# A change to a kernel

A Trainium2 kernel in raw Bass. Each change is traced through the code before it is run; then its result is given, and at the end why.

## The inputs

From the reference program:

~~~python
kernel_name = 'mk_macaron_d2_jaxref_r4_5e682b'
~~~

The reference program's inputs, by name, type and shape:

~~~text
L0_attn_x: float32 [2, 1024, 512]
L0_attn_Wq: float32 [512, 512]
L0_attn_bq: float32 [512]
L0_attn_Wk: float32 [128, 512]
L0_attn_bk: float32 [128]
L0_attn_Wv: float32 [128, 512]
L0_attn_bv: float32 [128]
L0_attn_Wo: float32 [512, 512]
L0_attn_bo: float32 [512]
L0_ffn_gate_w: float32 [512, 1536]
L0_ffn_up_w: float32 [512, 1536]
L0_ffn_down_w: float32 [1536, 512]
L0_ffn_gate_scale: float32 [1536]
L0_ffn_up_scale: float32 [1536]
L0_ffn_down_scale: float32 [512]
L1_attn_w_attn: float32 [512, 1536]
L1_attn_w_proj: float32 [512, 512]
L1_ffn_w_gate: float32 [2048, 512]
L1_ffn_w_up: float32 [2048, 512]
L1_ffn_w_down: float32 [512, 2048]
~~~

## The kernel

This version passes the check below. Parts that the changes do not touch are left out, as marked.

~~~python
from collections import defaultdict
from contextlib import ExitStack
import numpy as np
import concourse.bass as bass
from concourse import mybir
F32 = mybir.dt.float32
F32R = mybir.dt.float32r
F16 = mybir.dt.float16
BF16 = mybir.dt.bfloat16
FP8 = mybir.dt.float8e4
ALU = mybir.AluOpType
ACT = mybir.ActivationFunctionType
AX = mybir.AxisListType
P = 128
BATCH, SEQ, D = 2, 1024, 512
TOK = BATCH * SEQ
NT = TOK // P
ST = SEQ // P
KT = D // P
CH = 512
NC = TOK // CH
CT = CH // P
HEADS, HD = 16, 32
HPG = P // HD
KV0 = 4
VW = HD + 1
HALF = P // 2
# ... lines 28 to 47 left out
STACK = 3 * HD
HEADS_ALL, GROUPS_ALL = BATCH * HEADS, BATCH * HPG
UNITS = HPG * ST
def is_ffn(s):
    return STAGES[s][0] == "f"
def names_of_group(s, g):
    return "qk" if g % HPG == 0 or STAGES[s] == "a1" else "q"
class Beside:
    def __init__(self, plan):
        self.plan, self.waiting, self.running = plan, [], []
    def tick(self, starts=1):
        for job in list(self.running):
            self.advance(job)
        for _ in range(min(starts, len(self.waiting))):
            self.start(self.waiting.pop(0))
    def start(self, job):
        self.running.append(job)
        self.advance(job)
    def advance(self, job):
        self.plan += job.pop(0)
        if not job:
            self.running = [j for j in self.running if j is not job]
    def busy(self, job):
        return any(j is job for j in self.waiting + self.running)
    def finish(self, job):
        while self.busy(job):
# ... lines 74 to 77 left out
def make_plan():
# ... lines 79 to 81 left out
    def norm(s, c):
        jobs = [[[("ln_stats", s, c * CT + i)], [("ln_norm", s, c * CT + i)],
                 [("ln_tp", s, c * CT + i), ("ln_lo", s, c * CT + i)]] for i in range(CT)]
        last_norm[s, c] = jobs[-1]
        norms.waiting += jobs
    def split(*piece):
        return [[("w_in", *piece)], [("w_split", *piece)]]
    def rounded(*piece):
        return [[("w_in", *piece)], [("q8", *piece)], [("q_a", *piece)], [("q_b", *piece)],
                [("w_keep", *piece)]]
    def again(*piece):
        return [[("w_back", *piece)]]
    def ffn_weights(s, g, names):
        kind = STAGES[s]
        job = split if kind == "f1" else rounded if s == 0 else again
        jobs = [job(s, n, g, i) for n in names for i in range(KT * WIDE[kind] // D)]
# ... lines 98 to 105 left out
    def ffn(s):
        kind = STAGES[s]
        groups, mts = GROUPS[kind], MTS[kind]
        plan.append(("begin", s))
# ... lines 110 to 115 left out
        def down(g, c):
            weights.finish(last_weight[s, g, "down"])
            for i in range(CT):
# ... lines 119 to 144 left out
                tick(mts - 1)
                if pending:
                    down(*pending)
                pending = (g, c)
        down(*pending)
        weights.flush()
    def attention(s):
        grouped = STAGES[s] == "a0"
        norms.flush()
        plan.append(("begin", s))
        plan.append(("v_ones", s))
        plan.append(("k_ones", s))
        v_weights = Beside(plan)
        v_weights.waiting += [split(s, "v", 0, k) for k in range(1 if grouped else KT)]
        def group_jobs(g):
            return [[[("piece", s, g, n, i)], [("piece_out", s, g, n, i)]]
                    for i in range(4) for n in names_of_group(s, g)]
        def row_unit(u):
            n, i = divmod(u, ST)
            if n < HEADS_ALL:
                plan.append(("row", s, n, (u - AHEAD) % ST))
                if i == ST - 1:
                    side.start([[], [], [("m_tp", s, n)], [("m_lo", s, n)]])
        def values(b):
            if grouped:
                return [[[("v_chunk", s, b, c)], [("v_turn", s, b, c)], [("v_out", s, b, c)]]
                        for c in range(2)]
            return [[[("v_tile", s, b, t)], [("v_out", s, b, t)]] for t in range(ST)]
        first = Beside(plan)
        first.waiting += group_jobs(0)
        while first.waiting or first.running:
            first.tick()
            v_weights.tick()
        v_weights.flush()
        for j in range(HPG):
            for n in "qk":
                plan.append(("stack", s, 0, n, j))
        side = Beside(plan)
        side.waiting += values(0)
        tiles, wait = len(side.waiting), 2
        for u in range(-wait, AHEAD):
            side.tick((u + wait) * tiles // (AHEAD + wait)
                      - (u + wait - 1) * tiles // (AHEAD + wait))
            if u >= 0:
                row_unit(u)
        side.flush()
        beside = defaultdict(list)
        def put(jobs, first, step):
            for k, job in enumerate(jobs):
                beside[first + step * k].append(job)
        for g in range(GROUPS_ALL):
            at, b = g * UNITS, g // HPG
            if g + 1 < GROUPS_ALL:
                put(group_jobs(g + 1), at + 2 * ((g + 1) % HPG == 0), 2)
            if g + 2 < GROUPS_ALL:
                put(group_weights(s, g + 2), at + 20, 2)
            put([split(s, "o", g, 0)], at + 23, 0)
            if g % HPG == 2:
                c = 0 if b else 2
                last_norm.update({(s + b, c): [], (s + b, c + 1): []})
                put([[[("ln_stats", s + b, t)], [], [("ln_norm", s + b, t)], [],
                      [("ln_tp", s + b, t)], [("ln_lo", s + b, t)]]
                     for t in range(c * CT, (c + 2) * CT)], at + 15, 3)
            if grouped and g % HPG == 0:
                put([[[("bias_x", s, b, t)]] for t in range(ST)], at + 1, 1)
        last = (GROUPS_ALL - 1) * UNITS
        jobs = first_weights(s + 1)
        put(jobs, last + 2, (UNITS - 4) // len(jobs))
        if grouped:
            put(values(1), HEADS * ST + (PV_LAG + 1) // 2 * 2 - 7, 3)
        else:
            put(values(1), HEADS * ST + (PV_LAG + 1) // 2 * 2 - 8, 1)
        behind = []
        def times_v(n, jt):
            plan.append(("pv", s, n, jt))
            if jt == ST - 1:
# ... lines 221 to 227 stand in the diff
            n, i = divmod(u, ST)
            g, at = divmod(u, UNITS)
            side.tick(0)
            row_unit(u + AHEAD)
            for z in range(1 if SEQ - i * P <= CH else 2):
                plan.append(("key", s, n, i, z))
            plan.append(("e_mask", s, n, i))
            behind.append((n, i))
            if len(behind) > PV_LAG and i % 2 == 1:
                times_v(*behind.pop(0))
                times_v(*behind.pop(0))
            for job in beside.pop(u, []):
                side.start(job)
            if g + 1 < GROUPS_ALL:
                for j, when in enumerate((17, 18, 24, 31)):
                    if at == when:
                        for m in names_of_group(s, g + 1):
                            plan.append(("stack", s, g + 1, m, j))
        for unit in behind:
            times_v(*unit)
        side.flush()
    plan += [("x_in", t) for t in range(CT)]
    norm(0, 0)
    norm(0, 1)
    weights.waiting += first_weights(0) + ffn_weights(0, 0, ("down",))
    for first, last in ((CT, 2 * CT), (2 * CT, 3 * CT), (3 * CT, NT)):
        norms.tick()
        weights.tick()
        plan += [("x_in", t) for t in range(first, last)]
    while weights.busy(last_weight[0, 0, "up"]):
        norms.tick()
        weights.tick()
    for s in range(len(STAGES)):
        (ffn if is_ffn(s) else attention)(s)
    return plan
RAISED = {
    "ln_stats": ("ln_bn", "ln_mv", "ln_ve", "ln_rs", "ln_sh"), "ln_norm": ("ln_nm",),
    "ln_tp": ("ln_tp", "ln_hi"), "ln_lo": ("ln_lo",),
    "w_split": ("w_hi", "w_lo"), "q8": ("q_half", "q_low"),
    "q_a": ("q_up", "q_down", "q_big"), "q_b": ("q_nan", "q_over", "q_out"),
    "gu": ("gate", "up", "silu", "prod", "a_hi"), "a_lo": ("a_lo",),
    "k_ones": ("k_ones",), "v_ones": ("v_ones",),
    "piece": ("proj",), "v_tile": ("v_mm",), "v_chunk": ("v_mm", "v_bias"), "v_turn": ("v_tp",),
    "v_out": ("v_out",), "bias_x": ("x_pool",),
    "row": ("s_q", "row_max"), "m_tp": ("m_tp", "m_hi"), "m_lo": ("m_lo",),
    "key": ("s_k", "exp"), "e_mask": ("e_mask",), "pv": ("pv",), "take": ("y_take",),
    "y_rec": ("y_rec",), "y_mul": ("y_mul",), "y_hi": ("y_hi",), "y_lo": ("y_lo",), "oproj": ("o_proj", "x_add"),
}
def raised(step):
    kind = step[0]
    if kind == "down":
        return ("down", "dso", "x_pool") if STAGES[step[1]] == "f0" else ("down", "x_add")
    if kind == "piece_out":
        return ("rope", "qk_hi", "qk_lo") if STAGES[step[1]] == "a0" else ("qk_hi", "qk_lo")
    return RAISED.get(kind, ())
class Order:
    def __init__(self, plan):
        counts, kinds = defaultdict(int), defaultdict(int)
        self.value, self.place, self.names = {}, {}, set()
        for step in plan:
            for name in raised(step):
                counts[name] += 1
                self.value[name, step] = counts[name]
                self.names.add(name)
            self.place[step] = kinds[step[0]]
            kinds[step[0]] += 1
    def at(self, name, *step):
        return self.value[name, step]
    def nth(self, *step):
        return self.place[step]
BANKS = 8
EMPTIED_BY = {"piece": "piece_out", "v_tile": "v_out", "v_turn": "v_out", "m_tp": "m_lo",
              "ln_tp": "ln_lo"}
def banks_wanted(step):
    kind = step[0]
    if kind == "gu":
        return 2
    if kind == "row":
        return 1 + ((step[-1] + 1) * P > CH)
    if kind == "pv":
        return int(step[-1] == 0)
    return int(kind in ("key", "down", "ln_tp", "piece", "v_tile", "v_chunk", "v_turn", "m_tp",
                        "oproj"))
def bank_turns(plan):
    at = {step: now for now, step in enumerate(plan)}
    banks, earlier, used, empty = {}, {}, {}, [-1] * BANKS
    for now, step in enumerate(plan):
# ... lines 315 to 317 left out
        first = min(range(BANKS - width + 1), key=lambda i: max(empty[i:i + width]))
# ... lines 319 to 322 left out
        if step[0] == "pv":
            then = at[("take",) + step[1:-1]]
# ... lines 325 to 329 left out
def strip_turns(plan, size):
    place, before, at = {}, {}, defaultdict(int)
    held = defaultdict(list)
    for step in plan:
        if step[0] != "key" or step[4] > 0:
            continue
        unit = step[1:4]
        key = step[1]
        width = SEQ - unit[2] * P
        begin = at[key] if at[key] + width <= size else 0
        at[key] = end = begin + width
        place[unit] = (begin, end)
        over = [u for u, lo, hi in held[key] if lo < end and hi > begin]
        before[unit] = over[-1] if over else None
        held[key] = [(u, lo, hi) for u, lo, hi in held[key] if not (lo < end and hi > begin)]
        held[key].append((unit, begin, end))
# ... lines 346 to 349 left out
    def wait_ge(self, sem, value):
        if self.met.get(sem.name, 0) < value:
            self.met[sem.name] = value
            self.engine.wait_ge(sem, value)
def build(nc, a, out):
    plan = make_plan()
    order = Order(plan)
    at, nth = order.at, order.nth
    banks, bank_earlier = bank_turns(plan)
    e32_place, e32_before = strip_turns(plan, E32)
    with ExitStack() as ctx:
        def sbuf(scope, name, shape, dt=F32):
            return scope.enter_context(nc.sbuf_tensor(name, shape, dt))
        sem = {n: ctx.enter_context(nc.semaphore(n)) for n in sorted(order.names)}
        const = ctx.enter_context(nc.semaphore("const"))
        x_in = [ctx.enter_context(nc.semaphore(f"x_in{t}")) for t in range(NT)]
        raw_in = [ctx.enter_context(nc.semaphore(f"raw_in{i}")) for i in range(2)]
        stacked = {n: [ctx.enter_context(nc.semaphore(f"{n}_st{j}")) for j in range(HPG)]
                   for n in "qk"}
        rden_out = ctx.enter_context(nc.semaphore("rden_out"))
        inverse = nc.dram_tensor("inverse", (HPG, SEQ), F32, kind="Internal").ap()
        rden_in = ctx.enter_context(nc.semaphore("rden_in"))
        moved = [ctx.enter_context(nc.semaphore(f"moved{i}")) for i in range(2)]
# ... lines 373 to 376 left out
        rounded = nc.dram_tensor("rounded", (3, GROUPS["f0"], PIECES, P, D), F32,
# ... lines 378 to 388 left out
        stats = sbuf(ctx, "stats", [P, CT, 6])
# ... lines 390 to 401 left out
        T = {}
        for s, kind in enumerate(STAGES):
            t = T[s] = {}
            with ExitStack() as sc:
                tag = f"s{s}{kind}"
                if is_ffn(s):
# ... lines 408 to 413 left out
                    t["a"] = [[sbuf(sc, f"{tag}a{b}{p}", [P, mts, CH], F32R) for p in range(2)]
                              for b in range(2)]
                    t["silu"] = [sbuf(sc, f"{tag}silu{i}", [P, CH]) for i in range(2)]
                    t["prod"] = [sbuf(sc, f"{tag}prod{i}", [P, CH]) for i in range(2)]
# ... lines 418 to 424 left out
                else:
                    kv = KV0 if kind == "a0" else HEADS
                    t["kv"] = kv
                    t["v"] = sbuf(sc, f"{tag}v", [P, ST, kv, VW])
                    t["kst"] = sbuf(sc, f"{tag}kst", [P, HPG, SEQ], F32R)
                    t["qst"] = sbuf(sc, f"{tag}qst", [P, HPG, SEQ], F32R)
# ... lines 431 to 437 left out
                    rows = sbuf(sc, f"{tag}rows", [2 * HD, 4, P], F32R)
                    t["mrow"] = [[rows[0:ST, 2 * i + p, :] for p in range(2)] for i in range(2)]
                    t["den"] = rows[HD:2 * HD, 0, :].bitcast(F32)
# ... lines 441 to 449 left out
                    t["ysb"] = [sbuf(sc, f"{tag}ysb{i}", [HALF + VW, CH]) for i in range(2)]
        def h_chunk(s, c):
            if is_ffn(s):
                return [q[:, :, c % 2 * CH:(c % 2 + 1) * CH] for q in (hA, T[s]["hB"])[c // 2]]
            return [q[:, :, c % 2 * CH:(c % 2 + 1) * CH] for q in hA]
        def last_piece(s, g, i):
            return ("piece", s, g, names_of_group(s, g)[-1], i)
        def h_read(s, c):
            if not is_ffn(s) and c >= 2:
                return sem["proj"], at("proj", *last_piece(s, HPG - 1, 2 * (c % 2) + 1))
# ... lines 460 to 467 left out
        def x_done(s, t):
            c, i = divmod(t, CT)
            if s < 0:
                return x_in[t], 16
# ... lines 472 to 476 left out
            return sem["x_add"], at("x_add", "oproj", s, (t // ST + 1) * HPG - 1, t % ST)
        def x_before(s, g, t):
# ... lines 479 to 481 left out
            return sem[name], at(name, "down", s, g - 1, t // CT, t % CT)
        def w_source(s, name, g, i):
            if is_ffn(s):
                return a[name + STAGES[s][1]][g][:, i * D:(i + 1) * D]
            return a[name + STAGES[s][1]][i if name == "v" else g % HPG]
# ... lines 487 to 495 left out
        def w_read(s, name, g, i):
            p = s - 1
            if is_ffn(s):
                if g >= 2:
                    read = [(sem["down"], at("down", "down", s, g - 2, NC - 1, CT - 1))]
# ... lines 501 to 505 left out
                if is_ffn(p):
                    return [(sem["down"], at("down", "down", p, GROUPS[STAGES[p]] - 2, NC - 1,
                                             CT - 1))]
                return [(sem["proj"], at("proj", *last_piece(p, GROUPS_ALL - 1, 3)))]
            if name in "qk":
                if g >= 2:
                    return [(sem["proj"], at("proj", *last_piece(s, g - 2, 3)))]
                read = [(sem["down"], at("down", "down", p, GROUPS[STAGES[p]] - 2, NC - 1,
                                         CT - 1))]
# ... lines 515 to 537 left out
        def y_moved(s, n):
            return moved[n % 2], 64 * (nth("y_move", s, n) // 2 + 1)
        def k_stack(s, n):
            g, j = divmod(n, HPG)
            return ("stack", s, g if STAGES[s] == "a1" else g // HPG * HPG, "k", j)
        def stage_read(s, n, g):
            before = [h for h in range(g) if n in names_of_group(s, h)]
            return [stack_in("stack", s, before[-1], n, j) for j in range(HPG)] if before else []
        raw_steps = [step for step in plan if step[0] == "w_in"]
        q_steps = [step[1:] for step in plan if step[0] == "q8"]
        def q_set_of(piece):
            return T[0]["q_sets"][nth("q8", *piece) % 3]
        def q_before(piece):
            k = nth("q8", *piece)
# ... lines 552 to 563 left out
        def raw_of(step):
            k = nth("w_in", *step)
            return raw[k % 2], raw_in[k % 2], 16 * (k // 2 + 1)
        def read_by(step, k):
            kind = step[0]
            if kind == "pv":
                return sem["y_take"], at("y_take", "take", *step[1:3])
# ... lines 571 to 579 left out
            name = {"gu": "prod", "row": "row_max", "key": "exp", "v_chunk": "v_bias",
# ... lines 581 to 594 left out
        def head_of(s, n):
            g, j = divmod(n % HEADS, HPG)
            return (HPG * j + g, j, j) if STAGES[s] == "a0" else (n % HEADS, j, n % HEADS)
        def v_of(s, jt):
            return jt // CT if STAGES[s] == "a0" else jt
        def halves(ps, width):
            return ps[:, 0:1, 0:width] if width <= CH else ps[:, :, 0:width // 2]
        def key_cols(jt):
            width = SEQ - jt * P
            cols = max(width, 2 * P)
            pieces = 1 if cols <= CH else 2
            return width, cols, pieces, cols // pieces
        scale = float(1.0 / np.sqrt(np.float32(HD)))
# ... lines 608 to 610 left out
        def tensor_program(pe):
# ... lines 612 to 630 left out
            def gu(s, g, c, m):
# ... lines 632 to 635 left out
                on.wait_ge(sem["ln_lo"], at("ln_lo", "ln_lo", s, c * CT + CT - 1))
# ... lines 637 to 652 left out
            def piece(s, g, n, i):
                first, b = 0 if n == "q" else 2, g // HPG
                cols = slice(i * CH // 2, (i + 1) * CH // 2)
                ps = bank_of(("piece", s, g, n, i))
                on.wait_ge(*w_ready(s, n, g))
                on.wait_ge(sem["ln_lo"], at("ln_lo", "ln_lo", s, (2 * b + i // 2) * CT + CT - 1))
                wv = [wmem[:, g % 2, first + p, :].rearrange("p (k m) -> p k m", k=KT)
                      for p in range(2)]
                products(ps[:, 0, 0:CH // 2], [(wv[wp][:, k, :], hA[hp][:, k, cols])
                                               for k in range(KT) for wp, hp in THREE],
                         sem["proj"])
            def v_tile(s, b, t):
                ps = bank_of(("v_tile", s, b, t))
                on.wait_ge(*w_ready(s, "v", 0))
                on.wait_ge(sem["ln_lo"], at("ln_lo", "ln_lo", s, (2 * b + t // CT) * CT + CT - 1))
# ... lines 668 to 670 left out
            def v_chunk(s, b, c):
                ps = bank_of(("v_chunk", s, b, c))
                on.wait_ge(*w_ready(s, "v", 0))
                on.wait_ge(sem["ln_lo"], at("ln_lo", "ln_lo", s, (2 * b + c) * CT + CT - 1))
                wv = [q[:, 0, :].rearrange("p (k m) -> p k m", k=KT) for q in T[s]["vw"]]
                products(ps[:, 0, :], [(wv[wp][:, k, :], hA[hp][:, k, c * CH:(c + 1) * CH])
                                       for k in range(KT) for wp, hp in THREE], sem["v_mm"])
            def v_turn(s, b, c):
# ... lines 679 to 681 left out
                for i in range(CT):
# ... lines 683 to 685 left out
            def row(s, n, i):
                q_st, k_st = T[s]["qst"], T[s]["kst"]
                g, j = divmod(n, HPG)
                width = (i + 1) * P
                cols = max(width, 2 * P)
                pieces = 1 if cols <= CH else 2
                ps = bank_of(("row", s, n, i))
                on.wait_ge(*stack_in("stack", s, g, "q", j))
                on.wait_ge(*stack_in(*k_stack(s, n)))
                pw = cols // pieces
# ... lines 696 to 699 left out
            def m_tp(s, n):
                ps = bank_of(("m_tp", s, n))
                on.wait_ge(sem["row_max"], at("row_max", "row", s, n, LAST_ROW))
                pe.transpose(ps[0:ST, 0, 0:P], T[s]["negmax"][n % 2][:],
                             ident[:]).then_inc(sem["m_tp"], 1)
            def key(s, n, jt, z):
                q_st, k_st = T[s]["qst"], T[s]["kst"]
                j = n % HPG
                width, cols, pieces, pw = key_cols(jt)
                q0 = SEQ - cols
                ps = bank_of(("key", s, n, jt, z))
                on.wait_ge(sem["k_ones"], at("k_ones", "k_ones", s))
                on.wait_ge(m_in[n % 2], 32 * (nth("m_lo", s, n) // 2 + 1))
# ... lines 713 to 715 left out
            def pv(s, n, jt):
                _, _, kv = head_of(s, n)
                v = T[s]["v"]
                begin, end = e32_place[s, n, jt]
                e = T[s]["e32"][:, begin:end].rearrange("p (t c q) -> p t c q", c=2, q=HALF)
# ... lines 721 to 726 left out
                on.wait_ge(sem["exp"], at("exp", "key", s, n, jt, pieces - 1))
                on.wait_ge(sem["e_mask"], at("e_mask", "e_mask", s, n, jt))
                for c in range(2):
                    ins = pe.matmul(psum[c * HALF:c * HALF + VW, bank, jt * HALF:CH],
# ... lines 731 to 733 left out
            def oproj(s, g, t):
                yt, o_w = T[s]["yT"], T[s]["o_w"]
                ps = bank_of(("oproj", s, g, t))
                on.wait_ge(sem["y_lo"], at("y_lo", "y_lo", s, g))
# ... lines 738 to 740 left out
            steps = {"ln_tp": ln_tp, "gu": gu, "down": down, "piece": piece, "v_tile": v_tile,
                     "v_chunk": v_chunk, "v_turn": v_turn, "row": row, "m_tp": m_tp, "key": key,
                     "pv": pv, "oproj": oproj}
            for kind, *where in plan:
                if kind in steps:
                    steps[kind](*where)
        def scalar_program(act):
            on = Waits(act)
            def begin(s):
# ... lines 750 to 760 left out
            def ln_tp(s, t):
                c = t // CT
                first, _ = banks["ln_tp", s, t][0], 0
                src = psum[:, first, :].rearrange("p (k q) -> p k q", k=KT)
                cols = slice(t % CT * P, (t % CT + 1) * P)
# ... lines 766 to 768 left out
                act.activation(h_chunk(s, c)[HI][:, :, cols], src,
# ... lines 770 to 795 left out
                               scale=NAN_SCALE).then_inc(sem["q_big"], 1)
            def gu(s, g, c, m):
                t, k = T[s], nth("gu", s, g, c, m)
                bank = banks["gu", s, g, c, m][0]
                if k >= 2:
                    on.wait_ge(sem["prod"], k - 1)
                on.wait_ge(sem["gate"], at("gate", "gu", s, g, c, m))
                if STAGES[s] == "f0":
                    on.wait_ge(scales_in, 48 * (1 + (s > 0)))
                    mt = g * MTS["f0"] + m
                    act.activation(t["silu"][k % 2][:], psum[:, bank, :], ACT.Silu,
                                   scale=t["gs"][:, mt:mt + 1]).then_inc(sem["silu"], 1)
                else:
                    act.activation(t["silu"][k % 2][:], psum[:, bank, :],
                                   ACT.Silu).then_inc(sem["silu"], 1)
                n = g * NC + c
                if n >= 2:
                    g2, c2 = divmod(n - 2, NC)
                    on.wait_ge(sem["down"], at("down", "down", s, g2, c2, CT - 1))
                on.wait_ge(sem["prod"], at("prod", "gu", s, g, c, m))
                act.activation(t["a"][n % 2][HI][:, m, :], t["prod"][k % 2][:],
                               ACT.Copy).then_inc(sem["a_hi"], 1)
            def piece_out(s, g, n, i):
                cols = slice(i * CH // 2, (i + 1) * CH // 2)
                dst = T[s]["stage"][n][HI][:, cols]
                for free in stage_read(s, n, g):
                    on.wait_ge(*free)
                if STAGES[s] == "a0":
                    buf = tmp_of(("piece_out", s, g, n, i))
                    on.wait_ge(sem["rope"], at("rope", "piece_out", s, g, n, i))
                    act.activation(dst, buf[:, 0:CH // 2], ACT.Copy).then_inc(sem["qk_hi"], 1)
                else:
                    src = psum[:, banks["piece", s, g, n, i][0], 0:CH // 2]
                    on.wait_ge(sem["proj"], at("proj", "piece", s, g, n, i))
                    act.activation(dst, src, ACT.Copy,
                                   scale=scale if n == "q" else 1.0).then_inc(sem["qk_hi"], 1)
            def v_chunk(s, b, c):
                k = tmp_place["v_chunk", s, b, c]
                src = psum[:, banks["v_chunk", s, b, c][0], :]
                on.wait_ge(*tmp_read(k - 2))
                on.wait_ge(bias_in, 6 * 16)
                on.wait_ge(sem["v_mm"], at("v_mm", "v_chunk", s, b, c))
                act.activation(tmp[k % 2][:], src, ACT.Identity,
                               bias=T[s]["bcol"][:, 5:6]).then_inc(sem["v_bias"], 1)
            def v_out(s, b, t):
                kv = T[s]["kv"]
                tiles = slice(t * CT, (t + 1) * CT) if kv == KV0 else slice(t, t + 1)
                fill, name = (("v_turn", s, b, t), "v_tp") if kv == KV0 else \
                    (("v_tile", s, b, t), "v_mm")
                src = psum[:, banks[fill][0], :].rearrange("p (t h d) -> p t h d", h=kv, d=HD)
                if b:
                    on.wait_ge(sem["pv"], at("pv", "pv", s, HEADS - 1, tiles.stop - 1))
                on.wait_ge(sem[name], at(name, *fill))
                act.activation(T[s]["v"][:, tiles, :, 0:HD], src,
                               ACT.Copy).then_inc(sem["v_out"], 1)
            def m_tp(s, n):
                src = psum[0:ST, banks["m_tp", s, n][0], 0:P]
                if n >= 2:
                    on.wait_ge(m_in[n % 2], 32 * (nth("m_lo", s, n) // 2))
                on.wait_ge(sem["m_tp"], at("m_tp", "m_tp", s, n))
                act.activation(T[s]["mrow"][n % 2][HI], src, ACT.Copy).then_inc(sem["m_hi"], 1)
            def key(s, n, jt, z):
                width, cols, pieces, pw = key_cols(jt)
                skip = cols - width
                begin_, _ = e32_place[s, n, jt]
                src = psum[:, banks["key", s, n, jt, z][0], skip:pw]
                before = e32_before[s, n, jt]
                on.wait_ge(const, CONSTS)
                if before:
                    on.wait_ge(sem["pv"], at("pv", "pv", *before))
                on.wait_ge(sem["s_k"], at("s_k", "key", s, n, jt, z))
                act.activation(T[s]["e32"][:, begin_ + z * pw:begin_ + (z + 1) * pw - skip],
                               src, ACT.Exp, bias=p_scale[:]).then_inc(sem["exp"], 1)
            def take(s, n):
                ysb, bank = T[s]["ysb"][n % 2], banks["pv", s, n, 0][0]
                if n >= 2:
                    on.wait_ge(*y_moved(s, n - 2))
# ... lines 873 to 878 stand in the diff
                if g:
                    on.wait_ge(sem["o_proj"], at("o_proj", "oproj", s, g - 1, ST - 1))
                on.wait_ge(sem["y_mul"], at("y_mul", "y_mul", s, g))
# ... lines 882 to 888 stand in the diff
        def vector_program(dve):
            on = Waits(dve)
            def begin(s):
                if s:
                    on.wait_ge(*x_done(s - 1, NT - 1))
                    all_kept(on)
            def ln_stats(s, t):
                on.wait_ge(*x_done(s - 1, t))
                dve.bn_stats(stats[:, t % CT, :], x[:, t, :]).then_inc(sem["ln_bn"], 1)
                on.wait_ge(sem["ln_bn"], at("ln_bn", "ln_stats", s, t))
                dve.bn_aggr(meanvar[:, t, :], stats[:, t % CT, :]).then_inc(sem["ln_mv"], 1)
            def ln_lo(s, t):
                c = t // CT
                src = psum[:, banks["ln_tp", s, t][0], :].rearrange("p (k q) -> p k q", k=KT)
                cols = slice(t % CT * P, (t % CT + 1) * P)
                hi, lo = [q[:, :, cols] for q in h_chunk(s, c)]
                if h_read(s, c):
                    on.wait_ge(*h_read(s, c))
                on.wait_ge(sem["ln_hi"], at("ln_hi", "ln_tp", s, t))
                dve.tensor_tensor(lo, src, hi.bitcast(F32),
                                  ALU.subtract).then_inc(sem["ln_lo"], 1)
            def q8_(*piece):
                buf, landed, value = raw_of(piece)
                m = FP8_TRN_MAX
                if q_before(piece):
                    on.wait_ge(sem["q_nan"], at("q_nan", "q_b", *q_before(piece)))
                on.wait_ge(landed, value)
                dve.tensor_scalar(q_set_of(piece)["low"][:], buf[:], m, -m, ALU.min,
                                  ALU.max, saturate=False).then_inc(sem["q_low"], 1)
            def q_b(*piece):
                q = q_set_of(piece)
                if q_before(piece):
                    on.wait_ge(sem["q_out"], at("q_out", "q_b", *q_before(piece)))
                on.wait_ge(sem["q_low"], at("q_low", "q8", *piece))
                on.wait_ge(sem["q_big"], at("q_big", "q_a", *piece))
                dve.scalar_tensor_tensor(q["base"][:], q["big"][:], 0.0, q["low"][:], ALU.mult,
                                         ALU.add).then_inc(sem["q_nan"], 1)
                on.wait_ge(sem["q_up"], at("q_up", "q_a", *piece))
                on.wait_ge(sem["q_down"], at("q_down", "q_a", *piece))
                dve.tensor_tensor(q["up"][:], q["up"][:], q["down"][:],
                                  ALU.subtract).then_inc(sem["q_over"], 1)
                for free in w_read(*piece):
                    on.wait_ge(*free)
                on.wait_ge(sem["q_nan"], at("q_nan", "q_b", *piece))
                on.wait_ge(sem["q_over"], at("q_over", "q_b", *piece))
                dve.tensor_tensor(w_place(*piece)[0], q["base"][:], q["up"][:],
                                  ALU.add).then_inc(sem["q_out"], 1)
            def gu(s, g, c, m):
                t, k = T[s], nth("gu", s, g, c, m)
                bank = banks["gu", s, g, c, m][1]
                silu, prod = t["silu"][k % 2], t["prod"][k % 2]
                if k >= 2:
                    on.wait_ge(sem["a_lo"], k - 1)
                on.wait_ge(sem["up"], at("up", "gu", s, g, c, m))
                on.wait_ge(sem["silu"], at("silu", "gu", s, g, c, m))
                if STAGES[s] == "f0":
                    on.wait_ge(scales_in, 48 * (1 + (s > 0)))
                    mt = g * MTS["f0"] + m
                    dve.scalar_tensor_tensor(prod[:], psum[:, bank, :], t["us"][:, mt:mt + 1],
                                             silu[:], ALU.mult,
                                             ALU.mult).then_inc(sem["prod"], 1)
                else:
                    dve.tensor_tensor(prod[:], psum[:, bank, :], silu[:],
                                      ALU.mult).then_inc(sem["prod"], 1)
            def a_lo(s, g, c, m):
                t, k, n = T[s], nth("gu", s, g, c, m), g * NC + c
                if n >= 2:
                    g2, c2 = divmod(n - 2, NC)
                    on.wait_ge(sem["down"], at("down", "down", s, g2, c2, CT - 1))
                hi, lo = [q[:, m, :] for q in t["a"][n % 2]]
                on.wait_ge(sem["a_hi"], at("a_hi", "gu", s, g, c, m))
                dve.tensor_tensor(lo, t["prod"][k % 2][:], hi.bitcast(F32),
                                  ALU.subtract).then_inc(sem["a_lo"], 1)
            def down(s, g, c, i):
                step = ("down", s, g, c, i)
                t, tile = T[s], c * CT + i
                src = psum[:, banks[step][0], :]
                if STAGES[s] == "f0":
                    k = nth(*step)
                    before = [b for b in plan_downs[s] if nth(*b) == k - 2]
# ... lines 969 to 980 left out
            def piece_out(s, g, n, i):
                t = T[s]
                step = ("piece_out", s, g, n, i)
                cols = slice(i * CH // 2, (i + 1) * CH // 2)
                src = psum[:, banks["piece", s, g, n, i][0], 0:CH // 2]
                hi, lo = [q[:, cols] for q in t["stage"][n]]
                if STAGES[s] == "a0":
                    k = tmp_place[step]
                    buf = tmp[k % 2]
                    col = t["bcol"][:, g % HPG:g % HPG + 1] if n == "q" else t["bcol"][:, 4:5]
# ... lines 991 to 993 left out
                    dve.scalar_tensor_tensor(buf[:, 0:CH // 2], src, col, t["rope"][n][:, cols],
# ... lines 995 to 998 left out
                    dve.tensor_tensor(lo, buf[:, 0:CH // 2], hi.bitcast(F32),
# ... lines 1000 to 1010 left out
            def row(s, n, i):
                step = ("row", s, n, i)
# ... lines 1013 to 1019 left out
                turn = nth(*step)
                if turn >= 2:
                    on.wait_ge(sem["row_max"], turn - 1)
                dve.tensor_tensor_reduce(
                    T[s]["masked"][turn % 2][:, 0:width].rearrange("p (z w) -> p z w", **bare),
# ... lines 1025 to 1027 left out
            def m_lo(s, n):
                hi, lo = T[s]["mrow"][n % 2]
                on.wait_ge(sem["m_hi"], at("m_hi", "m_tp", s, n))
                if n >= 2:
                    on.wait_ge(m_in[n % 2], 32 * (nth("m_lo", s, n) // 2))
                dve.tensor_tensor(lo, psum[0:ST, banks["m_tp", s, n][0], 0:P],
                                  hi.bitcast(F32), ALU.subtract).then_inc(sem["m_lo"], 1)
            def y_rec(s, g):
                for n in range((g + 1) * HPG - 2, (g + 1) * HPG):
                    on.wait_ge(*y_moved(s, n))
                dve.reciprocal(T[s]["den"], T[s]["den"]).then_inc(sem["y_rec"], 1)
            def y_lo(s, g):
                src = T[s]["y"][:].rearrange("p (c t q) -> p t c q", c=2, q=HALF)
# ... lines 1041 to 1043 left out
                on.wait_ge(sem["y_hi"], at("y_hi", "y_hi", s, g))
                dve.tensor_tensor(lo, src, hi.bitcast(F32),
                                  ALU.subtract).then_inc(sem["y_lo"], 1)
            def oproj(s, g, t):
                tile = g // HPG * ST + t
                src = psum[:, banks["oproj", s, g, t][0], :]
                if STAGES[s] == "a0":
                    on.wait_ge(sem["x_pool"], at("x_pool", "bias_x", s, g // HPG, t))
# ... lines 1052 to 1054 left out
                if g % HPG:
# ... lines 1056 to 1059 left out
            steps = {"begin": begin, "ln_stats": ln_stats, "ln_lo": ln_lo,
                     "q8": q8_, "q_b": q_b, "gu": gu, "a_lo": a_lo, "down": down,
                     "piece_out": piece_out, "row": row, "m_lo": m_lo,
                     "y_rec": y_rec, "y_lo": y_lo, "oproj": oproj}
            for kind, *where in plan:
                if kind in steps:
                    steps[kind](*where)
        def gpsimd_program(pool):
# ... lines 1068 to 1080 left out
            def begin(s):
# ... lines 1082 to 1103 left out
            def down(s, g, c, i):
                if STAGES[s] != "f0":
                    return
                step, tile = ("down", s, g, c, i), c * CT + i
# ... lines 1108 to 1110 left out
                pool.tensor_tensor(x[:, tile, :], x[:, tile, :], T[s]["dso"][nth(*step) % 2][:],
                                   ALU.add).then_inc(sem["x_pool"], 1)
            def v_ones(s):
                pool.memset(T[s]["v"][:, :, :, HD:VW], 1.0).then_inc(sem["v_ones"], 1)
# ... lines 1115 to 1119 left out
            def e_mask(s, n, jt):
                begin, _ = e32_place[s, n, jt]
                block = T[s]["e32"][:, begin:begin + P]
                on.wait_ge(sem["exp"], at("exp", "key", s, n, jt, 0))
                pool.affine_select(out=block, in_=block, compare_op=ALU.is_ge, fill=0.0, base=0,
                                   pattern=[[1, P]],
                                   channel_multiplier=-1).then_inc(sem["e_mask"], 1)
            def bias_x(s, b, t):
                tile = b * ST + t
                on.wait_ge(*x_done(s - 1, tile))
                on.wait_ge(sem["ln_nm"], at("ln_nm", "ln_norm", s, tile))
                on.wait_ge(bias_in, 6 * 16)
                pool.tensor_tensor(x[:, tile, :], x[:, tile, :], T[s]["bo"][:],
                                   ALU.add).then_inc(sem["x_pool"], 1)
            def y_mul(s, g):
                on.wait_ge(rden_in, HPG * 16 * (nth("y_rec", s, g) + 1))
                pool.tensor_tensor(T[s]["y"][:], T[s]["y"][:], T[s]["rden"][:],
                                   ALU.mult).then_inc(sem["y_mul"], 1)
            steps = {"begin": begin, "ln_stats": ln_stats, "w_split": w_split, "y_mul": y_mul,
                     "down": down, "v_ones": v_ones, "k_ones": k_ones, "bias_x": bias_x,
                     "e_mask": e_mask}
            for kind, *where in plan:
                if kind in steps:
                    steps[kind](*where)
        def sync_program(sp):
            on = Waits(sp)
            def begin(s):
                if s:
                    on.wait_ge(*x_done(s - 1, NT - 1))
                    all_kept(on)
                t = T[s]
                if STAGES[s] == "f0":
                    sp.dma_start(t["gs"][:], a["gscale"]).then_inc(scales_in, 16)
                    sp.dma_start(t["us"][:], a["uscale"]).then_inc(scales_in, 16)
                    sp.dma_start(t["ds"][:],
                                 a["dscale"].partition_broadcast(P)).then_inc(scales_in, 16)
                if STAGES[s] == "a0":
                    sp.dma_start(t["rope"]["q"][:], a["rope"][0]).then_inc(bias_in, 16)
                    sp.dma_start(t["rope"]["k"][:], a["rope"][1]).then_inc(bias_in, 16)
                    sp.dma_start(t["bcol"][:, 0:4], a["bq"]).then_inc(bias_in, 16)
                    sp.dma_start(t["bcol"][:, 4:5], a["bk"]).then_inc(bias_in, 16)
                    sp.dma_start(t["bcol"][:, 5:6], a["bv"]).then_inc(bias_in, 16)
                    sp.dma_start(t["bo"][:], a["bo"].partition_broadcast(P)).then_inc(bias_in, 16)
            def x_in_(t):
                sp.dma_start(x[:, t, :], x_rows[t]).then_inc(x_in[t], 16)
            def w_in(*piece):
                buf, landed, _ = raw_of(piece)
                k = nth("w_in", *piece)
                if k >= 2:
                    for free in raw_read(k - 2):
                        on.wait_ge(*free)
                sp.dma_start(buf[:], w_source(*piece)).then_inc(landed, 16)
            def w_keep(s, name, g, i):
                on.wait_ge(sem["q_out"], at("q_out", "q_b", s, name, g, i))
                sp.dma_start(kept_of(name, g, i),
                             w_place(s, name, g, i)[0].bitcast(F32)).then_inc(kept[g], 16)
            def w_back(s, name, g, i):
                for free in w_read(s, name, g, i):
                    on.wait_ge(*free)
                all_kept(on)
                sp.dma_start(w_place(s, name, g, i)[0].bitcast(F32),
                             kept_of(name, g, i)).then_inc(back[name][g % 2], 16)
            def stack(s, g, n, j):
                t = T[s]
                st = t["qst"] if n == "q" else t["kst"]
                order_ = (HI, LO, HI) if n == "q" else (HI, HI, LO)
                on.wait_ge(sem["qk_lo"], at("qk_lo", "piece_out", s, g, n, 3))
                if g > 0:
                    on.wait_ge(sem["s_k"], at("s_k", "key", s, (g - 1) * HPG + j, ST - 1, 0))
                for r, part in enumerate(order_):
                    sp.dma_start(st[r * HD:(r + 1) * HD, j, :].bitcast(F32),
                                 t["stage"][n][part][j * HD:(j + 1) * HD, :].bitcast(F32)
                                 ).then_inc(stacked[n][j], 16)
            def m_lo(s, n):
                t, j = T[s], n % HPG
                ready = (("m_hi", "m_tp"), ("m_lo", "m_lo"))
                for p, (name, kind) in enumerate(ready):
                    dst = t["qst"][STACK + p:STACK + p + 1, j, :].bitcast(F32)
# ... lines 1198 to 1230 stand in the diff
                    steps[kind](*where)
            for t in range(NT):
                on.wait_ge(*x_done(len(STAGES) - 1, t))
                sp.dma_start(out_rows[t], x[:, t, :]).then_inc(stored, 16)
            sp.wait_ge(stored, 16 * NT)
        with nc.Block() as block:
            block.sync(sync_program)
            block.tensor(tensor_program)
            block.scalar(scalar_program)
            block.vector(vector_program)
            block.gpsimd(gpsimd_program)
def rope_table():
    inv = np.float32(10000.0) ** (np.float32(-2.0) * np.arange(HD // 2, dtype=np.float32)
                                  / np.float32(HD))
    theta = np.arange(SEQ, dtype=np.float32)[:, None] * inv[None, :]
    table = np.tile((np.cos(theta) + np.sin(theta)).T, (2 * HPG, 1)).astype(np.float32)
    return np.stack([table / np.sqrt(np.float32(HD)), table]).astype(np.float32)
def layouts(i):
    def gate(w, gw):
        n = w.shape[1] // gw
        return w.reshape(KT, P, n, gw).transpose(2, 1, 0, 3).reshape(n, P, KT * gw)
    def down(w, gw):
        n = w.shape[0] // gw
        return w.reshape(n, gw // P, P, D).transpose(0, 2, 1, 3).reshape(n, P, gw // P * D)
    def cols(w):
        n = w.shape[1] // P
        return w.reshape(KT, P, n, P).transpose(2, 1, 0, 3).reshape(n, P, KT * P)
    def rows(w):
        return w.reshape(KT, P, D)
    def regroup(w):
        return w.reshape(*w.shape[:-1], HPG, HPG, HD).swapaxes(-3, -2).reshape(w.shape)
    wa = i["L1_attn_w_attn"]
    return {
        "x": i["L0_attn_x"].reshape(TOK, D),
        "gate0": gate(i["L0_ffn_gate_w"], 384), "up0": gate(i["L0_ffn_up_w"], 384),
        "down0": down(i["L0_ffn_down_w"], 384),
        "gscale": i["L0_ffn_gate_scale"].reshape(-1, P).T,
        "uscale": i["L0_ffn_up_scale"].reshape(-1, P).T,
        "dscale": i["L0_ffn_down_scale"],
        "gate1": gate(i["L1_ffn_w_gate"].T, 256), "up1": gate(i["L1_ffn_w_up"].T, 256),
        "down1": down(i["L1_ffn_w_down"].T, 256),
        "q0": cols(regroup(i["L0_attn_Wq"].T)), "k0": cols(i["L0_attn_Wk"].T),
        "v0": cols(i["L0_attn_Wv"].T), "o0": rows(regroup(i["L0_attn_Wo"]).T),
        "bq": regroup(i["L0_attn_bq"]).reshape(HPG, P).T, "bk": i["L0_attn_bk"].reshape(P, 1),
        "bv": i["L0_attn_bv"].reshape(P, 1), "bo": i["L0_attn_bo"],
        "q1": cols(wa[:, 0:D]), "k1": cols(wa[:, D:2 * D]), "v1": rows(wa[:, 2 * D:3 * D]),
        "o1": rows(i["L1_attn_w_proj"]),
        "rope": rope_table(),
    }
def kernel(**inputs):
    import concourse.bacc as bacc
    from concourse.bass_utils import run_bass_kernel_spmd
    arrays = {f"in_{n}": np.ascontiguousarray(v) for n, v in
              layouts({n: np.asarray(v) for n, v in inputs.items()}).items()}
    nc = bacc.Bacc("TRN2", target_bir_lowering=False, num_devices=1,
                   dynamic_dma_scratch_size=256)
    aps = {n[3:]: nc.dram_tensor(n, v.shape, F32, kind="ExternalInput").ap() for n, v in arrays.items()}
    out = nc.dram_tensor("out", (TOK, D), F32, kind="ExternalOutput").ap()
    build(nc, aps, out)
    r = run_bass_kernel_spmd(nc, [arrays], core_ids=[0])
    return r.results[0]["out"].reshape(BATCH, SEQ, D)
~~~

## The check

Each version is built for the chip and then run in the instruction-level simulator with its race detector on. The run must end, and the outputs must be finite and agree with the reference within bounds. A version can fail by a data race, a semaphore race, a deadlock, NaN or inf, wrong values, a read of memory that it has not written, or a refusal by the build. The simulator fills memory that was never written with NaN and refuses most reads of bytes that still belong to an earlier tile.

## Change 1, to the kernel above

~~~diff
--- before.py
+++ after.py
@@ -221,7 +221,7 @@
                 job = [[], [("take", s, n)], [("y_move", s, n)]]
                 g, j = divmod(n, HPG)
                 if j == HPG - 1:
-                    job += [[], [], [("y_rec", s, g)], [], [("y_mul", s, g)], [], [("y_hi", s, g)], [("y_lo", s, g)], []]
+                    job += [[], [], [("y_rec", s, g)], [], [("y_back", s, g)], [], [], [("y_mul", s, g)], [], [("y_hi", s, g)], [("y_lo", s, g)], []]
                     job += [[("oproj", s, g, t)] for t in range(ST)]
                 side.start(job)
         for u in range(HEADS_ALL * ST):
@@ -873,6 +873,22 @@
                 on.wait_ge(sem["pv"], at("pv", "pv", s, n, ST - 1))
                 act.activation(ysb[:], psum[0:HALF + VW, bank, :],
                                ACT.Copy).then_inc(sem["y_take"], 1)
+            def y_move(s, n):
+                t, (g, j) = T[s], divmod(n, HPG)
+                rows = slice(j * HD, (j + 1) * HD)
+                on.wait_ge(sem["y_take"], at("y_take", "take", s, n))
+                if g:
+                    on.wait_ge(sem["y_lo"], at("y_lo", "y_lo", s, g - 1))
+                    on.wait_ge(rden_out, 16 * (nth("y_rec", s, g - 1) + 1))
+                for c in range(2):
+                    cols, row = slice(c * CH, (c + 1) * CH), c * HALF
+                    sums = t["ysb"][n % 2]
+                    act.dma_start(t["y"][rows, cols],
+                                 sums[row:row + HD, :]).then_inc(moved[n % 2], 16)
+                    k = (2 * j + c) * CT
+                    act.dma_start(t["den"][k:k + CT, :],
+                                 sums[row + HD:row + VW, :].rearrange("o (a b) -> o a b", b=P)
+                                 ).then_inc(moved[n % 2], 16)
             def y_hi(s, g):
                 src = T[s]["y"][:].rearrange("p (c t q) -> p t c q", c=2, q=HALF)
                 hi = T[s]["yT"][HI][:].rearrange("p t (c q) -> p t c q", c=2)
@@ -882,7 +898,7 @@
                 act.activation(hi, src, ACT.Copy).then_inc(sem["y_hi"], 1)
             steps = {"begin": begin, "ln_tp": ln_tp, "w_split": w_split, "q8": q8_, "q_a": q_a,
                      "gu": gu, "ln_norm": ln_norm, "piece_out": piece_out, "v_chunk": v_chunk, "v_out": v_out, "m_tp": m_tp,
-                     "key": key, "take": take, "y_hi": y_hi}
+                     "key": key, "take": take, "y_move": y_move, "y_hi": y_hi}
             for kind, *where in plan:
                 if kind in steps:
                     steps[kind](*where)
@@ -1198,33 +1214,18 @@
                     on.wait_ge(sem[name], at(name, kind, s, n))
                     sp.dma_start(dst.rearrange("o (i q) -> o i q", q=P),
                                  t["mrow"][n % 2][p].bitcast(F32)).then_inc(m_in[n % 2], 16)
-            def y_move(s, n):
-                t, (g, j) = T[s], divmod(n, HPG)
-                rows = slice(j * HD, (j + 1) * HD)
-                on.wait_ge(sem["y_take"], at("y_take", "take", s, n))
-                if g:
-                    on.wait_ge(sem["y_lo"], at("y_lo", "y_lo", s, g - 1))
-                    on.wait_ge(rden_out, 16 * (nth("y_rec", s, g - 1) + 1))
-                for c in range(2):
-                    cols, row = slice(c * CH, (c + 1) * CH), c * HALF
-                    sums = t["ysb"][n % 2]
-                    sp.dma_start(t["y"][rows, cols],
-                                 sums[row:row + HD, :]).then_inc(moved[n % 2], 16)
-                    k = (2 * j + c) * CT
-                    sp.dma_start(t["den"][k:k + CT, :],
-                                 sums[row + HD:row + VW, :].rearrange("o (a b) -> o a b", b=P)
-                                 ).then_inc(moved[n % 2], 16)
             def y_rec(s, g):
                 t = T[s]
                 on.wait_ge(sem["y_rec"], at("y_rec", "y_rec", s, g))
-                turn = nth("y_rec", s, g) + 1
                 sp.dma_start(inverse[:].rearrange("j (c q) -> (j c) q", q=P),
                              t["den"]).then_inc(rden_out, 16)
-                on.wait_ge(rden_out, 16 * turn)
+            def y_back(s, g):
+                t = T[s]
+                on.wait_ge(rden_out, 16 * (nth("y_rec", s, g) + 1))
                 for j in range(HPG):
                     sp.dma_start(t["rden"][j * HD:(j + 1) * HD, :],
                                  inverse[j].partition_broadcast(HD)).then_inc(rden_in, 16)
-            steps = {"begin": begin, "y_move": y_move, "y_rec": y_rec, "x_in": x_in_, "w_in": w_in, "w_keep": w_keep,
+            steps = {"begin": begin, "y_rec": y_rec, "y_back": y_back, "x_in": x_in_, "w_in": w_in, "w_keep": w_keep,
                      "w_back": w_back, "stack": stack, "m_lo": m_lo}
             for kind, *where in plan:
                 if kind in steps:
~~~

### Trace

1. The diff, hunk by hunk.
 - Plan job: adds `("y_back", s, g)` and extra empty slots, so `y_mul`, `y_hi`, `y_lo` and `oproj` come later. Plan positions only.
 - Scalar program: gains `y_move`, which issues four `act.dma_start` from `ysb` into `y` and `den`, raising `moved`, with waits on `y_take`, `y_lo`, `rden_out`.
 - Scalar `steps`: registers `y_move`.
 - Sync program: drops `y_move`; `y_rec` keeps the DMA of `den` to `inverse`; new `y_back` waits on `rden_out` and fills `rden`, raising `rden_in`. `steps` is updated.

2. Names and counts. `y_back` is not in `RAISED`, so `raised` gives `()`. `nth("y_rec", s, g)` is looked up for a step still in the plan. `y_back` waits for `16 * (nth + 1)`, the same value as the old `turn`. Four loads then give 64 per group, and `y_mul` waits `HPG * 16 * (nth + 1)`, also 64 per group. `moved[n % 2]` still gets 4 x 16 = 64 per head, matching `y_moved`. The counts agree.

3. Legality. The moved DMAs go SBUF to SBUF, plain, with F32 sources. The Trainium skill's DMA page allows plain DMAs from SP or ACT as hardware-generated ones, and issuing them from another engine changes neither bytes nor partitions. Legal.

4. Buffers after the split of `y_rec`/`y_back`. Is `inverse` read before it lands? `on.wait_ge(rden_out, 16 * (nth("y_rec", s, g) + 1))` precedes the loads. Can the next group's `y_rec` overwrite `inverse` while it is read? The next `y_rec` on Vector needs `y_moved` for heads of group g+1, whose `y_move` waits `y_lo` of g, which follows `y_hi`, `y_mul` and the full `rden_in`. Closed. `den` is rewritten only after `rden_out` of g-1, and `y` only after `y_lo` of g-1. Closed by the waits carried along with `y_move`.

5. `y_move` against its new neighbours on Scalar. `take` raises `y_take` on the same engine, earlier in the plan (slot 1 against slot 2), and `y_move` waits on the semaphore value, so the DMA sees finished `ysb` bytes. That wait needs nothing later on Scalar.

6. Another wait, for `g > 0`: `on.wait_ge(sem["y_lo"], at("y_lo", "y_lo", s, g - 1))`. `y_lo` on Vector first does `on.wait_ge(sem["y_hi"], at("y_hi", "y_hi", s, g))`, and `y_hi` is an `act.activation` on Scalar. Does `y_hi(s, g - 1)` stand before `y_move(s, g * HPG)` in Scalar's program? Each program is emitted in plan order, so slot times decide.

7. Slots of the job for the last head of a group, from its start at time 0: 0 empty, 1 `take`, 2 `y_move`, 3 and 4 empty, 5 `y_rec`, 6 empty, 7 `y_back`, 8 and 9 empty, 10 `y_mul`, 11 empty, 12 `y_hi`, 13 `y_lo`, 14 empty, 15 to 22 `oproj`. `start` runs slot 0 at once; each later unit's `side.tick(0)` advances every running job by one slot, so slot k falls k units later.

8. Spacing of the jobs. `times_v` pops two units at each odd `i` once `len(behind) > PV_LAG`. ST = 1024 / 128 = 8, so a head's units leave as pairs (0,1), (2,3), (4,5), (6,7), and `jt == ST - 1` comes once every 8 units. The value of `PV_LAG` is in a line left out, but it shifts all heads alike and leaves the spacing at 8.

9. First trip, s the first attention stage, head 3 (g = 0, j = 3), job start at u0. `y_move(s, 3)` at u0+2 has `g = 0`, so no `y_lo` wait. `y_rec(s, 0)` at u0+5, `y_back` at u0+7, `y_mul` at u0+10, `y_hi(s, 0)` at u0+12, `y_lo(s, 0)` at u0+13. Head 4 (g = 1, j = 0) starts at u0+8: `take(s, 4)` at u0+9, `y_move(s, 4)` at u0+10. So Scalar's program has `y_move(s, 4)` two units before `y_hi(s, 0)`.

10. Can the wait be met otherwise? At that point `y_lo` in the first attention stage has been raised by no step, and the wait is for 1; `Waits.met` holds no entry for it on Scalar that would drop the wait, since no earlier `y_move` waited on it. Only Vector's `y_lo(s, 0)` gives the 1, and it waits for `y_hi` = 1, which only the blocked Scalar queue can give. Under the former slots `y_hi` sat at 9, ahead of 10, and `y_move` was on Sync, which had no part in `y_hi`; the combination here closes the cycle.

11. Middle and last trips. For every g from 1 to 7 the first head's `y_move` lands at +10 against `y_hi` of g-1 at +12; the last group boundary, head 27 to head 28, still lies within the unit loop if the lag is short, though the first boundary already decides. An extra tick could only change the order if one job advanced alone, and `tick` advances all running jobs together.

12. Weighing. Buffers, counts and operands hold. The cycle Scalar `y_move(s, 4)` waits on Vector `y_lo(s, 0)`, which waits on Scalar `y_hi(s, 0)` queued behind it, exists on every schedule, since queue order on Scalar is fixed. The forecast is a deadlock at the first boundary between head groups of the first attention stage, before any output is stored.

Verdict before the run: it deadlocks (chance of passing: 3 in 100).

### Result

The version deadlocked.

~~~text
DeadlockException: Deadlock detected!
simulate(): machine quiescent with 18 timeline(s) still parked — deadlock:
  Core 0: ACT waits for DVE, DVE waits for ACT.
  Core 0: ACT is stuck at I-17389 (EventSemaphore, just before kernel.py:886): y_lo (Sem150) is 0 and must be >= 1. DVE
~~~

## Trying a fix

Steps 9 and 10 found it: `Sem150` is `y_lo`, 0 where `y_move(s, 4)` on Scalar needs 1. The lengthened job line set it off. `y_lo` must precede that move in the plan; restoring its slot 10 also leaves `oproj` where it was, unlike delaying the move.

~~~diff
--- before.py
+++ after.py
@@ -222,5 +222,5 @@
                 g, j = divmod(n, HPG)
                 if j == HPG - 1:
-                    job += [[], [], [("y_rec", s, g)], [], [("y_back", s, g)], [], [], [("y_mul", s, g)], [], [("y_hi", s, g)], [("y_lo", s, g)], []]
+                    job += [[], [], [("y_rec", s, g)], [], [("y_back", s, g), ("y_mul", s, g)], [], [("y_hi", s, g)], [("y_lo", s, g)], []]
                     job += [[("oproj", s, g, t)] for t in range(ST)]
                 side.start(job)
~~~

`y_back` and `y_mul` share slot 7, `y_hi` takes 9 and `y_lo` 10. Head 4's `y_move` also falls at u0+10, but head 3's older job advances first, so its `y_lo` comes earlier in the plan. Scalar still issues the moves and Sync keeps the split. Counts are unchanged. The remaining risk is a wait in a left-out line that points later in the plan and now meets a Scalar queue held by `y_move`; this seems small. Chance of passing: 90 in 100.

The patched version passed the check.

The pass confirms that the cycle is gone and that no other fault showed under the check; the patched version was not run on a chip. The patch cures the fault by plan order and adds no wait. It gives up the two empty slots between `y_back` and `y_mul`, and the later `oproj`. "`y_lo` must precede that move" is too strong: the printed cycle needs only `y_hi` ahead of it.

## Why change 1 failed

The rule comes from the code: each engine's program is emitted in plan order, and a wait holds everything queued behind it.

Before the change `y_hi` was in slot 9, and `y_move` waited on Sync. The `rden` loads, which `y_mul` needs and through it `y_hi`, were issued there by `y_rec` in slot 5, ahead of that wait.

A chip would be harmed too (not run): the Trainium skill's PSUM page calls ScalarE and VectorE queues strict FIFO, and its hang page lists unsatisfiable semaphore waits as a cause.

The trace in hindsight. The forecast was right, and steps 6, 7, 9 and 10 decided it. One clause of step 10 is false: Sync did have a part in `y_hi`, since its `y_rec` issued the loads that raise `rden_in`, for which `y_mul` waits, and `y_hi` waits for `y_mul`. The former order was safe because `y_rec` in slot 5 stood ahead of head 4's `y_move` at +10. The verdict does not rest on that clause. Step 8 rested on the unprinted `PV_LAG` and is too broad in saying that it shifts all heads alike, since heads still in `behind` after the unit loop are emitted without ticks between them; for heads that leave within the loop the spacing of 8 holds. Step 11's remark on an extra tick is unsound: a tick before head 4's job starts would advance head 3's job without it. The printed unit loop has only one `side.tick(0)` per unit, so no such tick occurs. Step 10's claim that no earlier wait had set `met` is borne out by the stall itself. That result settles the cycle only; the buffer closings in step 4 are supported by the patched version, which passed with the same waits.

To carry over. When a step that waits moves to another engine, or plan slots shift around it, list the steps queued behind it on its engine and check that none is needed to meet its wait, counting plan slots across overlapping jobs.
